# A change to a kernel

A Trainium2 kernel in raw Bass. Each change is traced through the code before it is run; then its result is given, and at the end why.

## The inputs

From the reference program:

~~~python
kernel_name = 'mk_adaln_d1_jaxref_r8_d32ec3'
_drawn_inputs = setup_inputs
def setup_inputs(seed: int=0):
    np.random.seed(seed)
    _w = jnp.asarray
    def _L0_attn_setup():
        import jax, jax.numpy as jnp
        import numpy as np
        DIM = 128
        NUM_HEADS = 16
        DIM_HEAD = 64
        INNER = NUM_HEADS * DIM_HEAD
        def rotate_half(t):
            x1, x2 = jnp.split(t, 2, axis=-1)
            return jnp.concatenate([-x2, x1], axis=-1)
        def rope_pos(n, d, dtype=jnp.float32):
            inv_freq = 1.0 / 10000.0 ** (jnp.arange(0, d, 2, dtype=jnp.float32) / d)
            freqs = jnp.arange(n, dtype=jnp.float32)[:, None] * inv_freq[None, :]
            return jnp.concatenate([freqs, freqs], axis=-1).astype(dtype)
        def apply_rope(pos, t):
            return t * jnp.cos(pos) + rotate_half(t) * jnp.sin(pos)
        key = jax.random.key(seed)
        k1, k2, k3, k4 = jax.random.split(key, 4)
        b, n = (2, 256)
        x = jax.random.normal(k1, (b, n, DIM), dtype=jnp.float32)
        s = DIM ** (-0.5)
        Wq = jax.random.normal(k2, (DIM, INNER), dtype=jnp.float32) * s
        Wkv = jax.random.normal(k3, (DIM, 2 * DIM_HEAD), dtype=jnp.float32) * s
        Wo = jax.random.normal(k4, (INNER, DIM), dtype=jnp.float32) * INNER ** (-0.5)
        return {'x': x, 'Wq': Wq, 'Wkv': Wkv, 'Wo': Wo}
    _L0_attn_in = _L0_attn_setup()
    def _L0_ffn_setup():
        import jax, jax.numpy as jnp
        import numpy as np
        TOP_K = 2
        N_EXPERTS = 8
        key = jax.random.key(seed)
        k1, k2, k3, k4 = jax.random.split(key, 4)
        B, C, L, O, E = (8, 512, 128, 128, N_EXPERTS)
        scale = 1.0 / np.sqrt(L)
        return {'x': jax.random.normal(k1, (B, C, L), dtype=jnp.float32), 'gate_w': jax.random.normal(k2, (E, L), dtype=jnp.float32) * scale, 'expert_w': jax.random.normal(k3, (E, O, L), dtype=jnp.float32) * scale, 'expert_b': jax.random.normal(k4, (E, O), dtype=jnp.float32) * scale}
    _L0_ffn_in = _L0_ffn_setup()
    _L0_c = _w((lambda *s: np.random.randn(*s).astype(np.float32) * 0.05)(2, 128))
    _L0_wmod = _w((lambda *s: np.random.randn(*s).astype(np.float32) * 0.05)(128, 6 * 128) * 128 ** (-0.5))
    _d = {'L0_attn_x': _L0_attn_in['x'], 'L0_attn_Wq': _L0_attn_in['Wq'], 'L0_attn_Wkv': _L0_attn_in['Wkv'], 'L0_attn_Wo': _L0_attn_in['Wo'], 'L0_ffn_gate_w': _L0_ffn_in['gate_w'], 'L0_ffn_expert_w': _L0_ffn_in['expert_w'], 'L0_ffn_expert_b': _L0_ffn_in['expert_b'], 'L0_c': _L0_c, 'L0_wmod': _L0_wmod}
    _x0 = _d['L0_attn_x']
    _d['L0_attn_x'] = jax.random.normal(jax.random.fold_in(jax.random.key(seed), 1), (2, 1024, 128), dtype=_x0.dtype)
    del _x0
    return _d
def setup_inputs(seed=0):
    import zlib
    import numpy as np
    out = dict(_drawn_inputs(seed))
    spreads = {}
    factors = {'L0_ffn_expert_b': 6.066}
    for name, (base, spread) in spreads.items():
        noise = np.random.default_rng([zlib.crc32(name.encode()), seed]).standard_normal(out[name].shape)
        drawn = base * np.exp(spread * noise) if base else spread * noise
        out[name] = jnp.asarray(drawn.astype(out[name].dtype))
    for name, factor in factors.items():
        out[name] = (out[name] * factor).astype(out[name].dtype)
    return out
~~~

## The kernel

This version passes the check below. Parts that the changes do not touch are left out, as marked.

~~~python
import numpy as np
import concourse.bass as bass
from concourse import mybir
from contextlib import ExitStack
B, N, DIM = 2, 1024, 128
HEADS, DH = 16, 64
HALF = DH // 2
EXPERTS, TOPK = 8, 2
T = 128
TILES = N // T
PAIRS = HEADS // 2
STEPS = PAIRS * B
TOTAL = TILES * STEPS
BANK = 512
# ... lines 15 to 17 left out
SA, CA, GA, SB, CB, GB = range(6)
# ... lines 19 to 21 left out
def uses(j):
    return 1 if blocks(j) <= 4 else 2
def stages(j, step):
    table = {
        0: [("kv", j + 1)],
        1: [("wo", j - 1), ("comb_T", j - 2)],
        8: [("norm1_T", j + 2), ("bias", j - 2)],
# ... lines 29 to 43 stand in the diff
        at_stage[name, t] = (a, b)
        a, b = a + FILLS[name][0], b + FILLS[name][1]
    for name, t in HEAD:
        stage(name, t)
    for j in range(TILES):
        for step in range(STEPS):
            at_step[j, step] = (a, b)
            a, b = a + uses(j), b + uses(j)
# ... lines 52 to 57 left out
RSTD = {(1, 0): 1, (1, 1): 2}
# ... lines 59 to 64 left out
def added(t, n):
    return n + (t * (STEPS + B) + B)
# ... lines 67 to 70 left out
        step, first = step
# ... lines 72 to 85 left out
def build(nc, x, wq, wkv, wo, gate, expert_w, expert_b, c_t, wmod,
# ... lines 87 to 90 left out
    with ctx:
        def sb(name, shape, dt=f32):
            return ctx.enter_context(nc.sbuf_tensor(name, shape, dt))
        def bank(name, shape):
            return ctx.enter_context(nc.psum_tensor(name, shape, f32))
        def sem(name):
            return ctx.enter_context(nc.semaphore(name))
# ... lines 98 to 103 left out
        eb_sb = sb("eb_sb", [EXPERTS, DIM])
        wmod_sb = sb("wmod_sb", [DIM, 6 * DIM])
        c_sb = sb("c_sb", [DIM, B])
        cosq_sb, sinq_sb, cosk_sb, sink_sb = (sb(n, [T, TILES, DH]) for n in ("cosq", "sinq", "cosk", "sink"))
        ident_sb = sb("ident_sb", [T, T])
        mask_sb = sb("mask_sb", [T, T])
        ident_r = sb("ident_r", [T, T], f32r)
# ... lines 111 to 116 stand in the diff
        silu_rows = sb("silu_rows", [DIM, B, T])
        mod_cols = sb("mod_cols", [DIM, 4, B])
        gates = sb("gates", [T, 2, B, DIM])
        gate_tmp = sb("gate_tmp", [T, 3, 2 * B * DIM])
        stats = sb("stats", [T, B, 6])
        mean_var = sb("mean_var", [T, B, 2])
        var_eps = sb("var_eps", [T, B])
        rstd = sb("rstd", [T, B])
# ... lines 125 to 139 left out
        wide_cos = sb("wide_cos", [T, 2, HEADS // 2, DH])
        wide_sin = sb("wide_sin", [T, 2, HEADS // 2, DH])
        q_split = sb("q_split", [T, 2, B, PAIRS, 2, 2, DH], f32r)
# ... lines 143 to 148 left out
        recips = [sb(f"recips{i}", [T, 2]) for i in range(B)]
        recip_rows = [sb(f"recip_rows{i}", [T, 2, DH]) for i in range(B)]
# ... lines 151 to 154 left out
        sorted_l = sb("sorted_l", [T, B, 8])
        neg_top = sb("neg_top", [T, B])
        e_sorted = sb("e_sorted", [T, B, 8])
        e_sum = sb("e_sum", [T, B])
# ... lines 159 to 169 left out
        S = [bank(f"S{h}", [T, N]) for h in range(2)]
        bankA = bank("bankA", [T, BANK])
        bankB = bank("bankB", [T, BANK])
        o_ps = bank("o_ps", [T, BANK])
        q_ps = bank("q_ps", [T, BANK])
        o_out, o_query, o_expert, o_recip = (o_ps[:, i * T:(i + 1) * T] for i in range(4))
        def last_bank(t, half, b):
            if t == TILES - 1:
                return S[b][:, half * BANK:(half + 1) * BANK]
            return (S[half][:, BANK:2 * BANK], (o_ps, q_ps)[half][:])[b]
        def halves_swapped(columns):
# ... lines 181 to 188 stand in the diff
        stats_ready = sem("stats_ready")
        rstd_ready = sem("rstd_ready")
        normed1_ready = sem("normed1_ready")
        normed2_ready = sem("normed2_ready")
        fullA, fullB = sem("fullA"), sem("fullB")
        freeA, freeB = sem("freeA"), sem("freeB")
        k_parts = sem("k_parts")
        k_ready = sem("k_ready")
        wide_parts, wide_sum, wide_high = sem("wide_parts"), sem("wide_sum"), sem("wide_high")
        wide_ready = sem("wide_ready")
# ... lines 199 to 210 left out
        recips_ready = sem("recips_ready")
        rows_ready = sem("rows_ready")
# ... lines 213 to 220 left out
        sorted_ready = sem("sorted_ready")
        router_exp = sem("router_exp")
        comb_ready = sem("comb_ready")
        y_added = sem("y_added")
# ... lines 225 to 230 left out
        def _(sp):
            x_v = x.rearrange("b (j p) d -> p b j d", p=T)
            for b in range(B):
                sp.dma_start(x_sb[:, b, 0:2, :], x_v[:, b, 0:2, :]).then_inc(loaded["x0"], 16)
            sp.dma_start(ident_sb[:], ident).then_inc(loaded["consts"], 16)
            sp.dma_start(wkv_sb[:], wkv).then_inc(loaded["w"], 16)
            sp.dma_start(wq_sb[:], wq).then_inc(loaded["w"], 16)
            sp.dma_start(cosq_sb[:], cos_q.rearrange("(j p) d -> p j d", p=T)).then_inc(loaded["tables"], 16)
            sp.dma_start(sinq_sb[:], sin_q.rearrange("(j p) d -> p j d", p=T)).then_inc(loaded["tables"], 16)
            for b in range(B):
                sp.dma_start(x_sb[:, b, 2:TILES, :], x_v[:, b, 2:TILES, :]).then_inc(loaded["x1"], 16)
            sp.dma_start(wo_sb[:], wo.rearrange("(h p) d -> p h d", p=2 * DH)).then_inc(loaded["late"], 16)
            sp.dma_start(we_sb[:], expert_w).then_inc(loaded["late"], 16)
            sp.dma_start(gate_sb[:], gate).then_inc(loaded["late"], 16)
            sp.dma_start(eb_sb[:], expert_b).then_inc(loaded["late"], 16)
            def feed(j, hp, b, s):
                if not (isinstance(s, int) and s < 2):
                    sp.wait_ge(q_turned, s - 1)
                sp.dma_start(q_feed[b][:].bitcast(f32).rearrange("p h d -> p (h d)"),
                             q_split[:, j % 2, b].bitcast(f32).rearrange("p n h s d -> p (n h s d)")
                             [:, bass.ds(hp * 4 * DH, 4 * DH)]).then_inc(q_fed[b], 16)
            def store(t):
                for b in range(B):
                    if t == TILES - 1:
                        sp.wait_ge(out_last, b + 1)
                    else:
                        sp.wait_ge(out_ready, B * t + b + 1)
                    sp.dma_start(out[b, t * T:(t + 1) * T, :], (y_last if t == TILES - 1 else out_sb)[b][:]).then_inc(stored, 16)
            for j in range(TILES):
                if j == 0:
                    sp.wait_ge(wide_ready, 2)
                else:
                    sp.wait_ge(q_ready, (j - 1) * STEPS + 2)
                for b in range(B):
                    feed(j, 0, b, j * STEPS + b)
                if j >= 1:
                    sp.wait_ge(q_ready, (j - 1) * STEPS + PAIRS)
                with sp.Fori(1, PAIRS // 2) as hp:
                    for b in range(B):
                        feed(j, hp, b, hp * 2 + (j * STEPS + b))
                if j == 0:
# ... lines 272 to 289 stand in the diff
                    pe.wait_ge(qT_ready, s)
                turned = q_ps[:].bitcast(f32r)
                nc.tensor.transpose(turned[:, 0:T], q_feed[b][:, 0, :], ident_r[:])
                nc.tensor.transpose(turned[:, T:2 * T], q_feed[b][:, 1, :], ident_r[:]).then_inc(q_turned, 1)
            def qk(j, s, b, h):
                if h == 0:
                    pe.wait_ge(qT_ready, s + 1)
                if not (isinstance(s, int) and s < 1):
                    pe.wait_ge(probs[h], s)
                width = blocks(j) * T
                at, pieces = score_chunks(j)
                for c0, c1 in pieces:
                    nc.tensor.matmul(S[h][:, at + c0:at + c1], qT[b][:, h, :], k_stack[:, 0, b, c0:c1],
                                     start=True, stop=False)
                    nc.tensor.matmul(S[h][:, at + c0:at + c1], qT[b][:, h, :], k_stack[:, 1, b, c0:c1],
                                     start=False, stop=(c1 < width))
                nc.tensor.matmul(S[h][:, at + width - T:at + width], ident_bf[:], mask_bf[:],
                                 start=False, stop=True).then_inc(scores[h], 1)
# ... lines 308 to 321 left out
            def product_read(j, step):
                if isinstance(step, int) and step == 0:
                    if j >= 3:
                        pe.wait_ge(y_added, added(j - 3, STEPS))
                elif j >= 2:
                    pe.wait_ge(y_added, step + added(j - 2, 0))
# ... lines 328 to 342 left out
            def pv(j, s, step, b):
                pe.wait_ge(rows_ready, s + 1)
                nc.tensor.transpose(o_recip, recip_rows[b][:].rearrange("p h d -> p (h d)"), ident_sb[:])
                a_count, b_count = bank_counts(j, step)
                pe.wait_ge(freeA, a_count + uses(j))
                pe.wait_ge(freeB, b_count + uses(j))
# ... lines 349 to 355 left out
            def stage(name, t):
# ... lines 357 to 363 left out
                elif name == "kv":
                    pe.wait_ge(freeA, AT_STAGE["norm1_T", t][0] + 1)
# ... lines 366 to 369 left out
                    last.then_inc(fullB, 1)
# ... lines 371 to 385 left out
                elif name == "wo":
                    pe.wait_ge(o_free, (t + 1) * STEPS)
# ... lines 388 to 393 left out
                elif name == "norm2_T":
# ... lines 395 to 398 left out
                    last.then_inc(fullB, 1)
                elif name == "router":
                    nb_ = AT_STAGE["norm2_T", t][1]
                    pe.wait_ge(freeB, nb_ + 1)
# ... lines 403 to 407 left out
                elif name == "comb_T":
# ... lines 409 to 412 left out
                    last.then_inc(fullB, 1)
                elif name == "bias":
                    pe.wait_ge(freeB, AT_STAGE["comb_T", t][1] + 1)
# ... lines 416 to 432 left out
            def one_step(j, step, at, hp, b, prev, nxt):
# ... lines 434 to 436 left out
                for h in range(2):
# ... lines 438 to 440 left out
                    if h == 0 and isinstance(s, int) and s == TOTAL - 1:
                        last_projection(0, 0, PAIRS - 1)
                side_work(j, s, step, hp, b, prev is None)
                if prev is not None:
                    pv(prev[0], s - 1, prev[1], 1 - b)
            pe.wait_ge(silu_ready, 1)
            for n, m in enumerate((SA, CA, SB, CB)):
# ... lines 448 to 469 stand in the diff
                        with pe.Fori(step[0] // 2, step[1] // 2) as hp:
                            for b in range(B):
                                at = hp * 2 + b
                                one_step(j, at, (at, step[0]), hp, b, (j, (at - 1, step[0])), j)
                        continue
                    prev = (j, step - 1) if step else ((j - 1, STEPS - 1) if j else None)
                    nxt = j if step < STEPS - 1 else (j + 1 if j + 1 < TILES else None)
                    if step == STEPS - 1 and nxt is not None:
                        pe.wait_ge(freeA, AT_STAGE["k_T", nxt][0] + 1)
                    one_step(j, step, step, step // 2, step % 2, prev, nxt)
                    if step == 0 and j == 1:
                        pe.wait_ge(loaded["late"], 64)
# ... lines 482 to 486 left out
            pe.wait_ge(y_added, added(TILES - 3, STEPS))
# ... lines 488 to 502 left out
            stage(*TAIL[4])
            stage(*TAIL[5])
        @block.scalar
# ... lines 506 to 514 stand in the diff
            def keep_probs(j, s, at, b, h):
                a, _ = bank_counts(j, at)
                if uses(j) == 1 and h == 1:
# ... lines 518 to 520 left out
                if not (isinstance(s, int) and s < 2):
                    act.wait_ge(o_full, s)
                nc.scalar.copy(PT[b][h][:, 0:cols], bankA[:, 0:cols]).then_inc(freeA, 1)
            def exponential(j, s, b, h, turned):
# ... lines 525 to 528 left out
                nc.scalar.activation(P[h][:, 0:width], S[h][:, at:at + width], ACT.Exp,
                                     bias=least[:, h:h + 1], scale=-1.0,
                                     accum_out=sums[b][:, h:h + 1]).then_inc(probs[h], 1)
            def one_step(j, step, at, b, nxt):
# ... lines 533 to 536 left out
                for h in range(2):
                    keep_probs(j, s, at, b, h)
                    if nxt is not None:
# ... lines 540 to 543 left out
                        if not (isinstance(s, int) and s < 1):
                            act.wait_ge(recips_ready, s)
                        exponential(nxt, s + 1, 1 - b, h, turned)
            def stage(name, t):
                a, b = AT_STAGE[name, t]
                if name == "norm1_T":
                    act.wait_ge(fullA, a + 1)
                    if t == 0:
                        act.wait_ge(freeA, 1)
                    for i in range(B):
                        last = nc.scalar.activation(h1T[:, t % 2, i, :], bankA[:, i * T:(i + 1) * T], ACT.Identity,
                                                    bias=mod_cols[:, 0, i:i + 1], scale=mod_cols[:, 1, i:i + 1])
                    last.then_inc(freeA, 1)
                elif name == "norm2_T":
                    act.wait_ge(fullB, b + 1)
                    for i in range(B):
# ... lines 560 to 586 stand in the diff
            turn_queries(0, 0)
            turn_queries(1, 1)
            for h in range(2):
                exponential(0, 0, 0, h, None)
            for j in range(TILES):
                for step in plan(j):
                    if isinstance(step, tuple):
                        with act.Fori(step[0] // 2, step[1] // 2) as hp:
                            for b in range(B):
                                one_step(j, hp * 2 + b, (hp * 2 + b, step[0]), b, j)
                        continue
                    nxt = j if step < STEPS - 1 else (j + 1 if j + 1 < TILES else None)
# ... lines 599 to 604 stand in the diff
        def _(dve):
            links = [0]
            def link(ins):
# ... lines 608 to 615 left out
            def keep_probs(j, s, at, b, h):
                _, bc = bank_counts(j, at)
                if uses(j) == 1 and h == 0:
                    return
                first = 0 if uses(j) == 1 else 4
                cols = (blocks(j) - first) * T
                dve.wait_ge(fullB, bc + 1 if uses(j) == 1 else bc + (h + 1))
# ... lines 623 to 638 stand in the diff
                    if nxt is not None:
                        smallest(nxt, s + 1, h)
# ... lines 641 to 647 stand in the diff
                if prev is not None:
                    nc.vector.tensor_copy(recip_cols[:], o_recip).then_inc(cols_ready, 1)
                if j + 1 < TILES:
                    if not (isinstance(s, int) and s < 2):
                        dve.wait_ge(q_ready, s - 1)
                    rope(o_query, rope_cos[:, b], rope_sin[:, b], cosq_sb[:, j + 1, :], sinq_sb[:, j + 1, :], 2)\
                        .then_inc(rope_parts, 1)
                if prev is not None:
                    dve.wait_ge(cols_ready, s)
# ... lines 657 to 662 stand in the diff
                link(last)
                for i in range(B):
                    last = nc.vector.bn_aggr(mean_var_[:, i, :], stats_[:, i, :])
# ... lines 666 to 674 left out
            def norm1(t):
                if t < TILES:
                    dve.wait_ge(rstd_ready, RSTD[1, t])
                    if t >= 1:
                        dve.wait_ge(fullA, AT_STAGE["norm1_T", t - 1][0] + 1)
# ... lines 680 to 683 left out
            def norm2(t):
                dve.wait_ge(rstd_ready, RSTD[2, t])
                normalise(x_sb[:, :, t, :], normed2, mean_var2, rstd2, normed2_ready)
            def rope(columns, dst_cos, dst_sin, cos, sin, heads):
                nc.vector.tensor_tensor(dst_cos, columns.rearrange("p (h d) -> p h d", d=DH),
                                        cos.unsqueeze(1).to_broadcast([T, heads, DH]), ALU.mult)
# ... lines 690 to 695 stand in the diff
                    dve.wait_ge(fullB, b + 1)
                    kv = bankB[:, 0:B * 2 * DH].rearrange("p (b d) -> p b d", b=B)
                    nc.vector.tensor_copy(v_sb[:, :, t, :], kv[:, :, DH:2 * DH])
                    if t >= 1:
                        dve.wait_ge(k_ready, t)
                    for i in range(B):
                        last = rope(bankB[:, i * 2 * DH:i * 2 * DH + DH], k_cos[:, i:i + 1], k_sin[:, i:i + 1],
                                    cosk_sb[:, t, :], sink_sb[:, t, :], 1)
# ... lines 704 to 723 stand in the diff
                                            gates[:, 0], ALU.mult).then_inc(freeA, 1)
                elif name == "router":
# ... lines 726 to 732 left out
                    nc.vector.tensor_scalar(neg_top[:], sorted_l[:, :, 0], -1.0, None, ALU.mult).then_inc(sorted_ready, 1)
                    for i in range(B):
                        last = nc.vector.max_index(top_idx[:, i, :], sorted_l[:, i, :], logits[:, i, :])
                    link(last)
                    link(nc.vector.tensor_copy(top_idx_f[:], top_idx[:]))
                elif name == "comb_T":
                    dve.wait_ge(fullB, b + 1)
                    nc.vector.tensor_copy(combT[:], bankB[0:EXPERTS, 0:B * T].rearrange("p (b t) -> p b t", b=B))\
                        .then_inc(freeB, 1)
# ... lines 742 to 748 stand in the diff
                        for i in range(B):
                            last = nc.vector.tensor_copy(y[i][:], bankA[:, i * DIM:(i + 1) * DIM])
# ... lines 751 to 768 left out
                        ins.then_inc(summed, 1)
            def gate_y(t, i):
# ... lines 771 to 777 stand in the diff
                                             e_rec[:].unsqueeze(2).to_broadcast([T, B, TOPK]), ALU.mult))
                for i in range(B):
                    for k in range(TOPK):
# ... lines 781 to 786 stand in the diff
                nc.vector.tensor_tensor(comb[t % 2][:], comb_k[:, :, 0, :], comb_k[:, :, 1, :], ALU.add).then_inc(comb_ready, 1)
                dve.wait_ge(comb_ready, t + 1)
            dve.wait_ge(loaded["x0"], 16 * B)
# ... lines 790 to 794 left out
            nc.vector.tensor_copy(silu_rows[:], silu[:, 2, :].unsqueeze(2).to_broadcast([DIM, B, T])).then_inc(silu_ready, 1)
            norm1(0)
            dve.wait_ge(fullA, 1)
# ... lines 798 to 810 stand in the diff
            def gate_rows():
                g = gate_tmp[:, 2, :]
                link(nc.vector.tensor_scalar(gate_tmp[:, 0, :], g, -1.0, None, ALU.mult))
                link(nc.vector.tensor_tensor(gate_tmp[:, 1, :], g, gate_tmp[:, 0, :], ALU.max))
                nc.vector.tensor_scalar(gate_tmp[:, 1, :], gate_tmp[:, 1, :], 0.25, None, ALU.max)
                link(nc.vector.tensor_scalar(gate_tmp[:, 0, :], g, 0.0, 2.0, ALU.is_ge, ALU.mult))
                link(nc.vector.tensor_scalar(gate_tmp[:, 0, :], gate_tmp[:, 0, :], -1.0, None, ALU.add))
                link(nc.vector.tensor_tensor(gates[:].rearrange("p g b d -> p (g b d)"), gate_tmp[:, 0, :],
                                             gate_tmp[:, 1, :], ALU.mult))
            for j in range(TILES):
                for step in plan(j):
                    if isinstance(step, tuple):
# ... lines 823 to 829 stand in the diff
                                norm2_stats(j - 1)
                        continue
                    prev = j if step else (j - 1 if j else None)
# ... lines 833 to 843 stand in the diff
                            gate_y(j - 3, i)
                    if step == 0 and j >= 2:
# ... lines 846 to 861 stand in the diff
                gate_y(TILES - 3, i)
            def last_attention(i):
                tile_ = x_sb[:, i, TILES - 1, :]
                dve.wait_ge(wo_last, i + 1)
                nc.vector.tensor_tensor(attn[:, i, :], S[i][:, 0:DIM], gates[:, 0, i, :], ALU.mult)\
# ... lines 867 to 876 left out
            outputs(TILES - 1, STEPS, TOTAL, None, 0, TILES - 1, PAIRS - 1)
            last_attention(1)
            combine_weights(TILES - 2)
            norm2(TILES - 1)
            stage(*TAIL[0])
            stage(*TAIL[1])
# ... lines 883 to 888 stand in the diff
            for i in range(B):
                gate_y(TILES - 2, i)
            stage(*TAIL[4])
            sum_products(TILES - 1, 0, EXPERTS)
            dve.wait_ge(summed, summed_before(TILES, 0, 0))
            dve.wait_ge(fullA, AT_STAGE["bias", TILES - 1][0] + 1)
# ... lines 895 to 900 left out
        def _(pool):
# ... lines 902 to 906 left out
            def inverse_deviation(count, mean_var_, var_eps_, rstd_):
                pool.wait_ge(stats_ready, count)
                link(nc.gpsimd.tensor_scalar(var_eps_[:], mean_var_[:, :, 1], EPS, None, ALU.add))
                nc.gpsimd.tensor_tensor(rstd_[:], var_eps_[:], minus_half[:], ALU.pow).then_inc(rstd_ready, 1)
            def keys(t):
                pool.wait_ge(freeB, AT_STAGE["kv", t][1] + 1)
                if t >= 1:
                    pool.wait_ge(fullA, AT_STAGE["k_T", t - 1][0] + 1)
# ... lines 915 to 917 left out
                nc.gpsimd.tensor_tensor(k_split[:, :, 1, :], k_cos[:], k_split[:, :, 0, :].bitcast(f32),
                                        ALU.subtract).then_inc(k_ready, 1)
            def wide_queries(c):
                for i in range(B):
                    a, b = AT_STAGE[("q_first", "q_second")[c], 0]
                    pool.wait_ge((freeA, freeB)[i], (a, b)[i] + 1)
                    nc.gpsimd.tensor_tensor(wide_cos[:, i], wide_cos[:, i], wide_sin[:, i], ALU.add).then_inc(wide_sum, 1)
            def query_pair(j, step, hp, b):
# ... lines 926 to 930 left out
                nc.gpsimd.tensor_copy(pair[:, :, :, 0, :], rope_cos[:, b].unsqueeze(1)).then_inc(rope_high, 1)
                pool.wait_ge(rope_high, n)
                nc.gpsimd.tensor_tensor(pair[:, :, :, 1, :], rope_cos[:, b].unsqueeze(1),
                                        pair[:, :, :, 0, :].bitcast(f32), ALU.subtract).then_inc(q_ready, 1)
            def rows(s, b):
                pool.wait_ge(recips_ready, s + 1)
                if not (isinstance(s, int) and s < 2):
                    pool.wait_ge(o_full, s)
                nc.gpsimd.tensor_tensor(recip_rows[b][:], recips[b][:].unsqueeze(2).to_broadcast([T, 2, DH]),
                                        ones[:], ALU.mult).then_inc(rows_ready, 1)
# ... lines 941 to 943 left out
            def result(t, i):
                pool.wait_ge(y_ready, B * t + i + 1)
# ... lines 946 to 952 stand in the diff
            inverse_deviation(RSTD[1, 0], mean_var, var_eps, rstd)
# ... lines 954 to 960 stand in the diff
                for step in plan(j):
# ... lines 962 to 985 stand in the diff
            for i in range(B):
                result(TILES - 2, i)
def rope_tables():
    inv_freq = (1.0 / np.power(np.float32(10000.0), np.arange(0, DH, 2, dtype=np.float32) / np.float32(DH))).astype(np.float32)
# ... lines 990 to 994 left out
def kernel(L0_attn_x, L0_attn_Wq, L0_attn_Wkv, L0_attn_Wo, L0_ffn_gate_w, L0_ffn_expert_w, L0_ffn_expert_b,
# ... lines 996 to 998 left out
    cos_q, sin_q, cos_k, sin_k = rope_tables()
    later = np.arange(T)[None, :] > np.arange(T)[:, None]
# ... lines 1001 to 1017 left out
~~~

## The check

Each version is built for the chip and then run in the instruction-level simulator with its race detector on. The run must end, and the outputs must be finite and agree with the reference within bounds. A version can fail by a data race, a semaphore race, a deadlock, NaN or inf, wrong values, a read of memory that it has not written, or a refusal by the build. The simulator fills memory that was never written with NaN and refuses most reads of bytes that still belong to an earlier tile.

## Change 1, to the kernel above

~~~diff
--- before.py
+++ after.py
@@ -29,15 +29,17 @@
         9: [("norm2_T", j - 1), ("k_T", j + 1)],
         14: [("router", j - 1)],
     }
+    if j == 0:
+        table[0] = [("q_second", 0), ("kv", 1)]
     return [(name, t) for name, t in table.get(step, []) if 0 <= t < TILES]
-HEAD = [("norm1_T", 0), ("kv", 0), ("q_first", 0), ("q_second", 0), ("k_T", 0), ("norm1_T", 1)]
+HEAD = [("norm1_T", 0), ("kv", 0), ("q_first", 0), ("k_T", 0), ("norm1_T", 1)]
 TAIL = [("comb_T", TILES - 2), ("bias", TILES - 2), ("norm2_T", TILES - 1), ("router", TILES - 1),
         ("comb_T", TILES - 1), ("bias", TILES - 1)]
 FILLS = {"norm1_T": (1, 0), "kv": (0, 1), "q_first": (1, 1), "q_second": (1, 1), "k_T": (1, 0),
          "wo": (1, 0), "norm2_T": (0, 1), "router": (1, 0), "comb_T": (0, 1),
          "bias": (1, 0)}
 def ledger():
-    a, b = 1, 1
+    a, b = 1, 0
     at_step, at_stage = {}, {}
     def stage(name, t):
         nonlocal a, b
@@ -111,6 +113,7 @@
         ident_bf = sb("ident_bf", [T, T], bf16)
         mask_bf = sb("mask_bf", [T, T], bf16)
         minus_half = sb("minus_half", [T, B])
+        warm = sb("warm", [T, B])
         ones = sb("ones", [T, 2, DH])
         iota_sb = sb("iota_sb", [T, EXPERTS])
         silu = sb("silu", [DIM, 3, B])
@@ -181,8 +184,11 @@
             (pitch, parts), (_, n) = columns.ap
             return bass.AP(tensor=columns.tensor, offset=columns.offset + HALF,
                            ap=[[pitch, parts], [DH, n // DH], [-HALF, 2], [1, HALF]])
-        loaded = {n: sem(f"loaded_{n}") for n in ("x0", "x1", "mod", "tables", "consts", "w", "late")}
+        loaded = {n: sem(f"loaded_{n}") for n in ("x0", "x1", "mod", "tables", "consts", "w", "by_pool", "late")}
+        gates_full = sem("gates_full")
+        gates_read = sem("gates_read")
         masks_ready = sem("masks_ready")
+        halves_ready = sem("halves_ready")
         consts_ready = sem("consts_ready")
         silu_exp = sem("silu_exp")
         silu_ready = sem("silu_ready")
@@ -272,18 +278,19 @@
                     sp.wait_ge(wide_ready, 4)
                 else:
                     sp.wait_ge(q_ready, j * STEPS)
-                if j >= 3:
-                    store(j - 3)
                 with sp.Fori(PAIRS // 2, PAIRS) as hp:
                     for b in range(B):
                         feed(j, hp, b, hp * 2 + (j * STEPS + b))
+                if j >= 3:
+                    store(j - 3)
             for t in range(TILES - 3, TILES):
                 store(t)
             sp.wait_ge(stored, 16 * B * TILES)
         @block.tensor
         def _(pe):
             def fill(free, count):
-                pe.wait_ge(free, count)
+                if not (isinstance(count, int) and count < 1):
+                    pe.wait_ge(free, count)
             def queries(s, b):
                 pe.wait_ge(q_fed[b], s * 8 + (16 - 8 * b))
                 if not (isinstance(s, int) and s < 1):
@@ -448,22 +455,25 @@
                 last = nc.tensor.matmul(bankA[:, n * B:(n + 1) * B], wmod_sb[:, m * DIM:(m + 1) * DIM],
                                         silu[:, 2, :], start=True, stop=True)
             last.then_inc(fullA, 1)
-            for n, m in enumerate((GA, GB)):
-                for i in range(B):
-                    last = nc.tensor.matmul(bankB[:, (n * B + i) * DIM:(n * B + i + 1) * DIM], silu_rows[:, i, :],
-                                            wmod_sb[:, m * DIM:(m + 1) * DIM], start=True, stop=True)
-            last.then_inc(fullB, 1)
-            pe.wait_ge(loaded["consts"], 32)
+            pe.wait_ge(loaded["consts"], 16)
             pe.wait_ge(loaded["w"], 32)
             for name, t in HEAD:
                 stage(name, t)
+                if name == "q_first":
+                    for n, m in enumerate((GA, GB)):
+                        for i in range(B):
+                            last = nc.tensor.matmul(S[1][:, (n * B + i) * DIM:(n * B + i + 1) * DIM],
+                                                    silu_rows[:, i, :], wmod_sb[:, m * DIM:(m + 1) * DIM],
+                                                    start=True, stop=True)
+                    last.then_inc(gates_full, 1)
             queries(0, 0)
             queries(1, 1)
             ka, kb = AT_STAGE["k_T", 0]
             pe.wait_ge(freeA, ka + 1)
             pe.wait_ge(masks_ready, 1)
-            for h in range(2):
-                qk(0, 0, 0, h)
+            qk(0, 0, 0, 0)
+            pe.wait_ge(gates_read, 1)
+            qk(0, 0, 0, 1)
             for j in range(TILES):
                 for step in plan(j):
                     if isinstance(step, tuple):
@@ -506,9 +516,6 @@
         def _(act):
             act.dma_start(c_sb[:], c_t).then_inc(loaded["mod"], 16)
             act.dma_start(wmod_sb[:], wmod).then_inc(loaded["mod"], 16)
-            act.dma_start(mask_sb[:], mask).then_inc(loaded["consts"], 16)
-            act.dma_start(cosk_sb[:], cos_k.rearrange("(j p) d -> p j d", p=T)).then_inc(loaded["tables"], 16)
-            act.dma_start(sink_sb[:], sin_k.rearrange("(j p) d -> p j d", p=T)).then_inc(loaded["tables"], 16)
             def turn_queries(s, b):
                 act.wait_ge(q_turned, s + 1)
                 nc.scalar.copy(qT[b][:].rearrange("p h t -> p (h t)"), q_ps[:, 0:2 * T]).then_inc(qT_ready, 1)
@@ -560,27 +567,31 @@
                         last = nc.scalar.activation(h2T[:, t % 2, i, :], bankB[:, i * T:(i + 1) * T], ACT.Identity,
                                                     bias=mod_cols[:, 2, i:i + 1], scale=mod_cols[:, 3, i:i + 1])
                     last.then_inc(freeB, 1)
-                elif name in ("q_first", "q_second"):
-                    c = int(name == "q_second")
-                    for i in range(B):
-                        act.wait_ge(wide_sum, 2 * c + i + 1)
-                        nc.scalar.copy(q_split[:, 0, i, 4 * c:4 * c + 4, :, 0, :].rearrange("p n h d -> p (n h) d"),
-                                       wide_cos[:, i]).then_inc(wide_high, 1)
+                elif name == "q_first":
+                    wide_highs(0)
+                elif name == "router":
+                    act.wait_ge(sorted_ready, t + 1)
+                    for i in range(B):
+                        last = nc.scalar.activation(e_sorted[:, i, :], sorted_l[:, i, :], ACT.Exp,
+                                                    bias=neg_top[:, i:i + 1], accum_out=e_sum[:, i:i + 1])
+                    last.then_inc(router_exp, 1)
                 elif name == "k_T":
                     act.wait_ge(fullA, a + 1)
                     nc.scalar.copy(k_stack[:, :, :, t * T:(t + 1) * T],
                                    bankA[:].rearrange("p (s b t) -> p s b t", s=2, b=B)).then_inc(freeA, 1)
-                elif name == "router":
-                    act.wait_ge(sorted_ready, t + 1)
-                    for i in range(B):
-                        last = nc.scalar.activation(e_sorted[:, i, :], sorted_l[:, i, :], ACT.Exp,
-                                                    bias=neg_top[:, i:i + 1], accum_out=e_sum[:, i:i + 1])
-                    last.then_inc(router_exp, 1)
+            def wide_highs(c):
+                for i in range(B):
+                    act.wait_ge(wide_sum, 2 * c + i + 1)
+                    nc.scalar.copy(q_split[:, 0, i, 4 * c:4 * c + 4, :, 0, :].rearrange("p n h d -> p (n h) d"),
+                                   wide_cos[:, i]).then_inc(wide_high, 1)
+            act.wait_ge(halves_ready, 1)
+            nc.scalar.activation(warm[:], minus_half[:], ACT.Exp)
             act.wait_ge(loaded["mod"], 32)
             nc.scalar.activation(silu[:, 0, :], c_sb[:], ACT.Exp, scale=-1.0).then_inc(silu_exp, 1)
-            act.wait_ge(loaded["consts"], 32)
+            act.wait_ge(loaded["consts"], 16)
             nc.scalar.copy(ident_bf[:], ident_sb[:])
             nc.scalar.copy(ident_r[:], ident_sb[:])
+            act.wait_ge(loaded["by_pool"], 48)
             nc.scalar.copy(mask_bf[:], mask_sb[:]).then_inc(masks_ready, 1)
             for name, t in HEAD:
                 stage(name, t)
@@ -599,6 +610,8 @@
                     one_step(j, step, step, step % 2, nxt)
                     for name, t in stages(j, step):
                         stage(name, t)
+                    if step == 1 and j == 0:
+                        wide_highs(1)
             for name, t in TAIL:
                 stage(name, t)
         @block.vector
@@ -623,16 +636,22 @@
                 if not (isinstance(s, int) and s < 2):
                     dve.wait_ge(o_full, s)
                 nc.vector.tensor_copy(PT[b][h][:, first * T:first * T + cols], bankB[:, 0:cols]).then_inc(freeB, 1)
-            def reciprocals(s, b):
+            def reciprocals(j, s, b):
                 dve.wait_ge(probs[1], s + 1)
                 if not (isinstance(s, int) and s < 2):
                     dve.wait_ge(rows_ready, s - 1)
                 nc.vector.reciprocal(recips[b][:], sums[b][:]).then_inc(recips_ready, 1)
+                if j == 0:
+                    dve.wait_ge(recips_ready, s + 1)
+                    nc.vector.tensor_copy(recip_rows[b][:], recips[b][:].unsqueeze(2).to_broadcast([T, 2, DH]))\
+                        .then_inc(rows_ready, 1)
             def expert(j, step, hp, b):
                 dve.wait_ge(y_added, step + (added(j - 2, 0) - 1))
                 nc.vector.scalar_tensor_tensor(out=y[b][:], in0=o_expert, scalar=comb[j % 2][:, b, bass.ds(hp, 1)],
                                                in1=y[b][:], op0=ALU.mult, op1=ALU.add).then_inc(y_added, 1)
                 dve.wait_ge(y_added, step + added(j - 2, 0))
+            def later(j):
+                return uses(j) == 2
             def one_step(j, step, at, hp, b, nxt, prev, prev_hp, before):
                 s = step + j * STEPS
                 for h in range(2):
@@ -641,7 +660,7 @@
                     keep_probs(j, s, at, b, h)
                     if h == 0 and before is not None:
                         expert(*before)
-                reciprocals(s, b)
+                reciprocals(j, s, b)
                 outputs(j, step, s, hp, b, prev, prev_hp)
             def outputs(j, step, s, hp, b, prev, prev_hp):
                 dve.wait_ge(o_full, s + 1)
@@ -657,6 +676,8 @@
                     nc.vector.tensor_tensor(oT[prev % 2][:, 1 - b].rearrange("p h t -> p (h t)")
                                             [:, bass.ds(prev_hp * T, T)],
                                             o_out, recip_cols[:], ALU.mult).then_inc(o_free, 1)
+                if 2 <= j < TILES and not later(j) and not (isinstance(step, int) and step == 0):
+                    expert(j, step, hp, b)
             def norm_stats(tiles, stats_, mean_var_):
                 for i in range(B):
                     last = nc.vector.bn_stats(stats_[:, i, :], tiles[:, i, :])
@@ -690,6 +711,12 @@
                 return nc.vector.tensor_tensor(
                     dst_sin.rearrange("p h (x d) -> p h x d", x=2), halves_swapped(columns),
                     sin.rearrange("p (x d) -> p x d", x=2).unsqueeze(1).to_broadcast([T, heads, 2, HALF]), ALU.mult)
+            def wide_low(c, i):
+                dve.wait_ge(wide_high, 2 * c + i + 1)
+                heads = q_split[:, 0, i, 4 * c:4 * c + 4]
+                nc.vector.tensor_tensor(heads[:, :, :, 1, :].rearrange("p n h d -> p (n h) d"), wide_cos[:, i],
+                                        heads[:, :, :, 0, :].rearrange("p n h d -> p (n h) d").bitcast(f32),
+                                        ALU.subtract).then_inc(wide_ready, 1)
             def stage(name, t):
                 a, b = AT_STAGE[name, t]
                 if name == "kv":
@@ -704,20 +731,15 @@
                     last.then_inc(freeB, 1)
                 elif name in ("q_first", "q_second"):
                     c = int(name == "q_second")
-                    def low(i):
-                        dve.wait_ge(wide_high, 2 * c + i + 1)
-                        heads = q_split[:, 0, i, 4 * c:4 * c + 4]
-                        nc.vector.tensor_tensor(heads[:, :, :, 1, :].rearrange("p n h d -> p (n h) d"), wide_cos[:, i],
-                                                heads[:, :, :, 0, :].rearrange("p n h d -> p (n h) d").bitcast(f32),
-                                                ALU.subtract).then_inc(wide_ready, 1)
                     for i, (bank_, full, free, count) in enumerate(((bankA, fullA, freeA, a), (bankB, fullB, freeB, b))):
                         dve.wait_ge(full, count + 1)
                         if c == 1:
                             dve.wait_ge(wide_ready, i + 1)
                         rope(bank_[:], wide_cos[:, i], wide_sin[:, i], cosq_sb[:, 0, :], sinq_sb[:, 0, :], 8)\
                             .then_inc(free, 1)
-                    for i in range(B):
-                        low(i)
+                    if c == 0:
+                        for i in range(B):
+                            wide_low(0, i)
                 elif name == "wo":
                     dve.wait_ge(fullA, a + 1)
                     nc.vector.tensor_tensor(attn[:], bankA[:, 0:B * DIM].rearrange("p (b d) -> p b d", b=B),
@@ -742,7 +764,7 @@
                 elif name == "bias":
                     dve.wait_ge(fullA, a + 1)
                     if t < TILES - 2:
-                        dve.wait_ge(y_added, added(t, PAIRS))
+                        dve.wait_ge(y_added, added(t, PAIRS + (0 if later(t + 2) else 1)))
                         for i in range(B):
                             last = nc.vector.tensor_tensor(y[i][:], y[i][:], bankA[:, i * DIM:(i + 1) * DIM], ALU.add)
                     else:
@@ -771,7 +793,7 @@
                 if t >= 1:
                     dve.wait_ge(out_ready, B * (t - 1) + i + 1)
                 nc.vector.tensor_tensor(y_gated[i][:], y[i][:], gates[:, 1, i, :], ALU.mult).then_inc(y_ready, 1)
-            def combine_weights(t):
+            def top_weights(t):
                 dve.wait_ge(router_exp, t + 1)
                 link(nc.vector.reciprocal(e_rec[:], e_sum[:]))
                 link(nc.vector.tensor_tensor(top_w[:], e_sorted[:, :, 0:TOPK],
@@ -781,6 +803,7 @@
                         last = nc.vector.tensor_scalar(comb_k[:, i, k, :], iota_sb[:], top_idx_f[:, i, k:k + 1],
                                                        top_w[:, i, k:k + 1], ALU.is_equal, ALU.mult)
                 link(last)
+            def combine_weights(t):
                 if t >= 2:
                     dve.wait_ge(y_ready, B * (t - 1))
                     dve.wait_ge(fullB, AT_STAGE["comb_T", t - 2][1] + 1)
@@ -798,13 +821,14 @@
             cols = bankA[:, 0:4 * B].rearrange("p (m b) -> p m b", b=B)
             nc.vector.tensor_copy(mod_cols[:, 0:4:2, :], cols[:, 0:4:2, :])
             nc.vector.tensor_scalar_add(mod_cols[:, 1:4:2, :], cols[:, 1:4:2, :], 1.0).then_inc(freeA, 1)
-            dve.wait_ge(fullB, 1)
-            nc.vector.tensor_copy(gate_tmp[:, 2, :], bankB[:]).then_inc(freeB, 1)
-            dve.wait_ge(loaded["tables"], 64)
+            dve.wait_ge(loaded["tables"], 32)
+            dve.wait_ge(loaded["by_pool"], 48)
             norm1_stats(1)
             for name, t in HEAD:
                 if (name, t) == ("norm1_T", 1):
                     norm1(1)
+                    dve.wait_ge(gates_full, 1)
+                    nc.vector.tensor_copy(gate_tmp[:, 2, :], S[1][:, 0:BANK]).then_inc(gates_read, 1)
                 stage(name, t)
             for h in range(2):
                 smallest(0, 0, h)
@@ -823,7 +847,7 @@
                         with dve.Fori(step[0] // 2, step[1] // 2) as hp:
                             for b in range(B):
                                 one_step(j, hp * 2 + b, (hp * 2 + b, step[0]), hp, b, j, j, hp - (1 - b),
-                                         (j, hp * 2 + (b - 1), hp - (1 - b), 1 - b) if j >= 2 else None)
+                                         (j, hp * 2 + (b - 1), hp - (1 - b), 1 - b) if later(j) else None)
                         if step[1] == 8:
                             norm1(j + 2)
                             if j >= 1:
@@ -833,11 +857,14 @@
                     prev_hp = (step - 1) // 2 if step else PAIRS - 1
                     nxt = j if step < STEPS - 1 else (j + 1 if j + 1 < TILES else None)
                     before = None
-                    if step and j >= 2:
+                    if step and later(j):
                         before = (j, step - 1, (step - 1) // 2, 1 - step % 2)
-                    elif j >= 3:
+                    elif not step and j and later(j - 1):
                         before = (j - 1, STEPS - 1, PAIRS - 1, 1)
                     one_step(j, step, step, step // 2, step % 2, nxt, prev, prev_hp, before)
+                    if step == 0:
+                        for name, t in stages(j, step):
+                            stage(name, t)
                     if step == 0 and j >= 3:
                         dve.wait_ge(y_added, added(j - 3, STEPS))
                         for i in range(B):
@@ -846,16 +873,24 @@
                         combine_weights(j - 2)
                         for i in range(B):
                             nc.vector.memset(y[i][:], 0.0).then_inc(y_added, 1)
+                        if not later(j):
+                            expert(j, 0, 0, 0)
                     if step == 0 and j == 0:
                         gate_rows()
                         dve.wait_ge(loaded["x1"], 16 * B)
                         dve.wait_ge(consts_ready, 1)
                     if step == 8 and j >= 1:
                         norm2(j - 1)
-                    for name, t in stages(j, step):
-                        stage(name, t)
-                    if step == 0:
+                    if step:
+                        for name, t in stages(j, step):
+                            stage(name, t)
+                    if step == 1:
                         norm1_stats(j + 2)
+                    if step == 1 and j == 0:
+                        for i in range(B):
+                            wide_low(1, i)
+                    if step == STEPS - 1 and j >= 1:
+                        top_weights(j - 1)
             expert(TILES - 1, STEPS - 1, PAIRS - 1, 1)
             dve.wait_ge(y_added, added(TILES - 3, STEPS))
             for i in range(B):
@@ -883,6 +918,7 @@
             sum_products(TILES - 2, 0, 4)
             stage(*TAIL[3])
             sum_products(TILES - 2, 4, 6)
+            top_weights(TILES - 1)
             combine_weights(TILES - 1)
             sum_products(TILES - 2, 6, EXPERTS)
             dve.wait_ge(summed, summed_before(TILES - 1, 0, 0))
@@ -946,7 +982,11 @@
                 if t >= 1:
                     pool.wait_ge(stored, 16 * B * t)
                 nc.gpsimd.tensor_tensor(out_sb[i][:], y_gated[i][:], x_sb[:, i, t, :], ALU.add).then_inc(out_ready, 1)
-            nc.gpsimd.memset(minus_half[:], -0.5)
+            pool.dma_start(mask_sb[:], mask).then_inc(loaded["by_pool"], 16)
+            pool.dma_start(cosk_sb[:], cos_k.rearrange("(j p) d -> p j d", p=T)).then_inc(loaded["by_pool"], 16)
+            pool.dma_start(sink_sb[:], sin_k.rearrange("(j p) d -> p j d", p=T)).then_inc(loaded["by_pool"], 16)
+            nc.gpsimd.memset(minus_half[:], -0.5).then_inc(halves_ready, 1)
+            pool.wait_ge(halves_ready, 1)
             link(nc.gpsimd.memset(ones[:], 1.0))
             nc.gpsimd.iota(iota_sb[:], pattern=[[1, EXPERTS]], base=0, channel_multiplier=0,
                            allow_small_or_imprecise_dtypes=True).then_inc(consts_ready, 1)
@@ -954,7 +994,6 @@
             inverse_deviation(RSTD[1, 1], mean_var, var_eps, rstd)
             keys(0)
             wide_queries(0)
-            wide_queries(1)
             for j in range(TILES):
                 if 1 <= j < TILES - 1:
                     pool.wait_ge(q_turned, j * STEPS)
@@ -962,24 +1001,28 @@
                     if isinstance(step, tuple):
                         with pool.Fori(step[0] // 2, step[1] // 2) as hp:
                             for b in range(B):
-                                rows(hp * 2 + (j * STEPS + b), b)
+                                if j >= 1:
+                                    rows(hp * 2 + (j * STEPS + b), b)
                                 if j + 1 < TILES:
                                     query_pair(j, hp * 2 + b, hp, b)
                         if step[1] == 8 and j >= 1:
                             inverse_deviation(RSTD[2, j - 1], mean_var2, var_eps2, rstd2)
+                        if step[1] == 8 and j >= 3:
+                            for i in range(B):
+                                result(j - 3, i)
                         continue
-                    rows(j * STEPS + step, step % 2)
+                    if j >= 1:
+                        rows(j * STEPS + step, step % 2)
                     if j + 1 < TILES:
                         query_pair(j, step, step // 2, step % 2)
+                    if step == 0 and j == 0:
+                        wide_queries(1)
                     if step == 0 and j + 1 < TILES:
                         keys(j + 1)
-                    if step == 0 and j + 2 < TILES:
-                        inverse_deviation(RSTD[1, j + 2], mean_var, var_eps, rstd)
                     if step == 1 and j >= 1:
                         residual(j - 1)
-                    if step == 0 and j >= 3:
-                        for i in range(B):
-                            result(j - 3, i)
+                    if step == 1 and j + 2 < TILES:
+                        inverse_deviation(RSTD[1, j + 2], mean_var, var_eps, rstd)
             for i in range(B):
                 result(TILES - 3, i)
             inverse_deviation(RSTD[2, TILES - 1], mean_var2, var_eps2, rstd2)
~~~

### Trace

1. Hunks in order.
 - `stages`/`HEAD`/`ledger`: `q_second` moves from the head to step 0 of tile 0; bank B's count starts at 0.
 - New `warm` tile (8 bytes a partition) and semaphores `by_pool`, `gates_full`, `gates_read`, `halves_ready`.
 - SP: `store(j-3)` goes behind the second feed loop. PE: `fill` skips counts below 1; the gate matmuls move from bankB to `S[1]`.
 - ACT: three DMAs leave for Pool, `wide_highs` is split out, and a warm Exp is added.
 - DVE: writes `recip_rows` for tile 0; for tiles with `uses(j)==1` runs `expert` in `outputs`; splits `top_weights` from `combine_weights`; moves stages and `norm1_stats`.
 - Pool: takes the DMAs; `rows` only for j >= 1; `wide_queries(1)`, `result` and `inverse_deviation` move.

2. Ledger by hand from (1,0): norm1_T 0 at a=1, kv 0 at b=0, q_first (2,1), k_T 0 a=3, norm1_T 1 a=4, giving (5,2). Step 0 of tile 0 takes (5,2), q_second (6,3), kv 1 b=4, step 1 (7,5). The first bankB user is kv 0: its fill count is 0 and skipped, DVE waits `fullB` 1, and Pool `keys(0)` waits `freeB` 1. The removed gate fill took one `fullB` and one `freeB` with it, so the start of 0 agrees.

3. Loads. `consts` now has only `ident`: 16, and PE and ACT wait 16. `tables` has two q tables: 32. `by_pool` has three DMAs: 48, waited in full by ACT before `mask_bf` and by DVE before the head. Each wait is the total, so partial increments of several DMAs cannot satisfy it early; the Trainium skill's DMA page makes the full count the only proof of landing. Pool issues these first with no wait, so no cycle arises.

4. Does `warm` read unwritten bytes? `minus_half` is memset with `halves_ready`, and ACT waits 1. Pool waits as well before its own later use. Closed.

5. Gates in `S[1]`. Four matmuls of 128 columns fill 512 fp32, one bank, each single with `start=True`. The Trainium skill's PSUM page says a start clears written-bits, not data, so earlier columns survive. DVE waits `gates_full` before copying; PE waits `gates_read` before `qk(0,0,0,1)`. PE issues the gates before k_T, and DVE waits for them after q_first, so neither blocks the other. `gate_rows` later reads `gate_tmp[:, 2]` on DVE: is that RAW ordered? The `gates_read` wait on PE precedes the score that `smallest(0,0,1)` consumes, before `gate_rows` at step 0. That chain orders it.

6. q_second in tile 0. PE fills at freeA 6, freeB 3, given by ACT's and DVE's `keep_probs` of step 0. DVE leaves `outputs` and enters the stage at step 0, waits fullA 7 and fullB 4, and `wide_ready` i+1 before overwriting `wide_cos`/`wide_sin`. `wide_ready` follows ACT's read and Pool's sum of the first half, so WAR is covered. Pool after `query_pair(0,...)` waits freeA 7/freeB 4 and raises `wide_sum` to 3 and 4; ACT's `wide_highs(1)` after step 1 waits these; DVE's `wide_low(1,i)` after step 1 waits `wide_high` 3, 4. SP needs `wide_ready` 4 only for pairs 4 to 7. No cycle: step 1 itself needs only first-half pairs.

7. kv 1 follows: PE fills freeB 4, DVE waits fullB 5 and `k_ready` 1 (from `keys(0)`), Pool `keys(1)` waits freeB 5 after `wide_queries(1)`. DVE does not wait for that Pool work until step 1's end. Closed.

8. `recip_rows` on DVE. RAW on `recips`: `recips_ready, s+1`. Can it overwrite rows that PE still transposes? For s>=2 the preceding `outputs` waited `o_full` at s, the same bound that Pool's `rows` uses. At s=16 Pool waits `recips_ready` 17, raised by DVE after its `rows_ready` 16; the change of incrementing engine is ordered.

9. `expert` placement. The printed `blocks(j) <= 4` decides `later`; `blocks` is hidden, but the same predicate selects both paths. For an early tile, say j=2: memsets bring `y_added` to 2; `expert(2,0,0,0)` waits 1, giving 3; step 1 in `outputs` waits 2, gives 4; step 15 ends at 18. At j=3 step 0 PE waits `added(0,16)` = 18, and `before` is None because `later(2)` is false. On a change to a later tile `before` is again None; thereafter step 0 takes the previous tile's step 15. None is lost or doubled.

10. Is `o_expert` written when `outputs` reads it? `outputs` waits `o_full` s+1. The old early-tile path ran the expert next step with `keep_probs` h=0 returning at once, so it rested on that same wait. `product_read` at the next step waits for this expert before the product is replaced. The remaining o_ps writes are left out.

11. `bias` at step 8: early tiles have run experts 0 to 8, hence PAIRS + 1; later ones 0 to 7, hence PAIRS. Both are reached when DVE arrives there, and they cover RAW on `y`.

12. Weights. `top_weights(j-1)` at step 15 follows router j-1 at step 14; ACT supplies `router_exp` with no dependence on step 15. `combine_weights` of that tile runs at step 0 of tile j+1. The next rewrite of `comb_k` follows the `comb_ready` wait. The tail calls `top_weights(TILES-1)`, and TILES-2 was computed at the last tile's step 15.

13. Step 0 order on DVE now puts kv before gate/combine/memset. PE needs for kv only the previous tile's experts, finished already; step 1's product needs the memsets, and DVE reaches them without step 1. No cycle.

14. Statistics: `norm1_stats` at step 1, then Pool's inverse at step 1 after `residual`; DVE's wo precedes both. The order against `norm2_stats` after the loop is kept.

15. `result(j-3)` after the loop ending at 8 waits `stored` for tiles up to j-4, stored after tile j-1's feeds. `store(j-3)` waits for that result, with tile j's feeds already issued. `gate_y(j-3)` needs only result j-4. Closed.

16. No fault was found. The riskiest new access is the gate rows in `S[1]`, closed by `pe.wait_ge(gates_read, 1)`; next is the deferred `wide_cos` reuse, closed by `wide_ready, i + 1`. Hidden waits in the o_ps code leave some doubt. The forecast is a pass.

Verdict before the run: it passes the check (chance of passing: 80 in 100).

### Result

The version passed the check.

## Why change 1 passed

A near version failed with a data race:

~~~text
RaceCondition: Single-core race (core 0)
READ(y0) without proper synchronization with prior op WRITE(y0) which is DVE instruction #441, but this READ is only synchronized with DVE instructions through #437.
Prior Instruction I-8328 : DVE TensorScalarPtr wait:S[y_added]>=9 out=[dt.float32@y0_set:[[128, 128], [1, 128]]] in=[dt.float32@o_ps_set+256:[[512, 128], [1, 128]], dt.float32@comb0_set+4:[[16, 128], [1, 1]], dt.float32@y0_set:[[128, 128], [1, 128]]] op0=AluOpType.mult reverse0=False op1=AluOpType.add reverse1=False apply_transpose=False is_tensor_scalar_addr=False is_scalar_tensor_tensor=True is_tensor_tensor_scan=False negate_second_output=False  update:S[y_added]++1
[cut]
~~~

From that version to this one (the hunks that bear on the fault; 4 others are left out):

~~~diff
--- before.py
+++ after.py
@@ -761,5 +765,5 @@
                     dve.wait_ge(fullA, a + 1)
                     if t < TILES - 2:
-                        dve.wait_ge(y_added, added(t, PAIRS))
+                        dve.wait_ge(y_added, added(t, PAIRS + (0 if later(t + 2) else 1)))
                         for i in range(B):
                             last = nc.vector.tensor_tensor(y[i][:], y[i][:], bankA[:, i * DIM:(i + 1) * DIM], ALU.add)
~~~

The most exposed place is `bias` at step 8. Moving `expert` into `outputs` makes an early tile run one more accumulation before that stage.

Take j = 2, t = 0. Two memsets bring `y_added` to 2, and steps 0 to 7 bring it to 10. Step 8 then updates `y[0]` and brings it to 11. The last line of `expert` waits only `step + added(j - 2, 0)` = 10, so it does not cover its own write. The bias add reads `y[0]` next, on the same engine. `added(0, PAIRS)` is also 10 and is met before that write lands; `PAIRS + 1` makes it 11. For later tiles step 8 has run the updates only through step 7, so `PAIRS` remains right.

The near version had `added(t, PAIRS)`. Its message prints `wait:S[y_added]>=9` and `comb0` at +4, which is `expert(2, 8, 4, 0)`: step 8, batch 0. The reading instruction is cut away; it is likely the bias add.

The deciding rule is the message's: a read needs a wait or an explicit drain that covers the prior write, even on one engine. The Trainium skill's VectorE page agrees that the DRAIN after every DVE op does not make a same-engine read-after-write safe. Four other hunks differ and are not printed, but the message names only `y0`.

The trace in hindsight. The forecast was right. Step 11 decided it: the extra early-tile update before `bias` and the `PAIRS + 1` that covers it. It omitted the values 10 and 11, and that `expert`'s last wait misses its own write.

A false phrase, in step 11: "have run experts 0 to 8". There are eight experts. Steps 0 to 8 have run: nine updates, experts 0 to 3 for both batches and expert 4 for batch 0. "0 to 7" likewise names steps. Step 13's "only" is too narrow: the printed `kv` stage on PE also waits `freeA` for `norm1_T`.

Step 5's chain through `smallest` rests on left-out lines, as do step 9's `blocks` and step 10's `o_ps` writes. The pass settles those doubts for the simulator only; a chip run is not run.

To carry over. When an accumulation moves ahead of a reader on the same engine, recount the semaphore at the reader for each path, and check that its wait includes the last write's own increment.
